# Last tile's mixing step moved to plain fp32, with its PSUM evacuation shared by two engines

A Trainium2 kernel in raw Bass, reviewed for correctness before it was run.

## The reference

~~~python
import numpy as np
import jax
import jax.numpy as jnp
def _softmax(x, axis=-1):
    return jax.nn.softmax(x, axis=axis)
def _gelu(x):
    return jax.nn.gelu(x, approximate=True)
def _silu(x):
    return jax.nn.silu(x)
def _sigmoid(x):
    return jax.nn.sigmoid(x)
def _layernorm(x, axis=-1, eps=1e-05):
    m = jnp.mean(x, axis=axis, keepdims=True)
    v = jnp.var(x, axis=axis, keepdims=True)
    return (x - m) / jnp.sqrt(v + eps)
def _scatter_add(tgt, idx, src, axis=0):
    return tgt.at[idx].add(src)
def _segment_sum(src, seg, n):
    return jax.ops.segment_sum(src, seg, n)
kernel_name = 'mk_cond_resid_d2_seqx_r8_648957'
def setup_inputs(seed: int=0):
    np.random.seed(seed)
    _w = jnp.asarray
    def _rec_inputs():
        import jax
        import jax.numpy as jnp
        _rk = jax.random.key(seed)
        x = -7.109e-05 + 0.9999 * jax.random.normal(jax.random.fold_in(_rk, 1), (64, 32, 512), jnp.float32)
        _lenS = 32 - jax.random.randint(jax.random.fold_in(_rk, 7), (64,), 0, max(1, 32 // 4) + 1, jnp.int32)
        _lenS2 = 32 - jax.random.randint(jax.random.fold_in(_rk, 8), (64,), 0, max(1, 32 // 4) + 1, jnp.int32)
        itok_B_0_15 = jax.random.randint(jax.random.fold_in(_rk, 11), (64,), 0, 16, jnp.int32)
        itok_B_0_23 = jax.random.randint(jax.random.fold_in(_rk, 12), (64,), 0, 24, jnp.int32)
        return (x, itok_B_0_15, itok_B_0_23)
    x, itok_B_0_15, itok_B_0_23 = _rec_inputs()
    def _L0_cond_setup():
        import jax, jax.numpy as jnp
        import numpy as np
        B, C, T = (64, 32, 512)
        S, D = (16, 32)
        key = jax.random.key(seed)
        k1, k2, k3 = jax.random.split(key, 3)
        x = jax.random.normal(k1, (B, C, T), dtype=jnp.float32)
        condition = jax.random.randint(k2, (B,), 0, S, dtype=jnp.int64)
        bound = float(np.sqrt(6.0 / C))
        weights = jax.random.uniform(k3, (S, C, D), dtype=jnp.float32, minval=-bound, maxval=bound)
        return {'x': x, 'condition': condition, 'weights': weights}
    _L0_cond_all = _L0_cond_setup()
    _L0_cond_in = {k: v for k, v in _L0_cond_all.items() if k in ('weights',)}
    del _L0_cond_all
    def _L1_cond_setup():
        import jax, jax.numpy as jnp
        import numpy as np
        R = 16
        ALPHA = 32
        SCALING = ALPHA / R
        SLOTS = 32
        IN_F = 512
        OUT_F = 512
        B, T = (8, 128)
        key = jax.random.key(seed)
        k1, k2, k3, k4, k5, k6 = jax.random.split(key, 6)
        x = jax.random.normal(k1, (B, T, IN_F), dtype=jnp.float32)
        adapter_mapping = jax.random.randint(k2, (B,), 0, SLOTS, dtype=jnp.int32)
        W = jax.random.normal(k3, (OUT_F, IN_F), dtype=jnp.float32) * 0.02
        b = jax.random.normal(k4, (OUT_F,), dtype=jnp.float32) * 0.02
        lora_As = jax.random.normal(k5, (SLOTS, IN_F, R), dtype=jnp.float32) * 0.02
        lora_Bs = jax.random.normal(k6, (SLOTS, R, OUT_F), dtype=jnp.float32) * 0.02
        return {'x': x, 'adapter_mapping': adapter_mapping, 'W': W, 'b': b, 'lora_As': lora_As, 'lora_Bs': lora_Bs}
    _L1_cond_all = _L1_cond_setup()
    _L1_cond_in = {k: v for k, v in _L1_cond_all.items() if k in ('W', 'b', 'lora_As', 'lora_Bs')}
    del _L1_cond_all
    return {'x': x, 'itok_B_0_15': itok_B_0_15, 'itok_B_0_23': itok_B_0_23, 'L0_cond_weights': _L0_cond_in['weights'], 'L1_cond_W': _L1_cond_in['W'], 'L1_cond_b': _L1_cond_in['b'], 'L1_cond_lora_As': _L1_cond_in['lora_As'], 'L1_cond_lora_Bs': _L1_cond_in['lora_Bs']}
def reference(x, itok_B_0_15, itok_B_0_23, L0_cond_weights, L1_cond_W, L1_cond_b, L1_cond_lora_As, L1_cond_lora_Bs):
    import jax
    import jax.numpy as jnp
    def _L0_cond_ref(x, condition, weights):
        import jax, jax.numpy as jnp
        import numpy as np
        B, C, T = (64, 32, 512)
        S, D = (16, 32)
        W = weights[condition]
        return jnp.einsum('bct,bcd->bdt', x, W)
    def _L1_cond_ref(x, adapter_mapping, W, b, lora_As, lora_Bs):
        import jax, jax.numpy as jnp
        import numpy as np
        R = 16
        ALPHA = 32
        SCALING = ALPHA / R
        SLOTS = 32
        IN_F = 512
        OUT_F = 512
        B, T = (8, 128)
        base_out = jnp.einsum('bti,oi->bto', x, W) + b
        A = lora_As[adapter_mapping]
        Bm = lora_Bs[adapter_mapping]
        lora_h = jnp.einsum('bti,bir->btr', x, A)
        lora_out = jnp.einsum('btr,bro->bto', lora_h, Bm)
        return base_out + lora_out * SCALING
    x = x + _L0_cond_ref(x, itok_B_0_15, L0_cond_weights)
    x = x + _L1_cond_ref(x, itok_B_0_23, L1_cond_W, L1_cond_b, L1_cond_lora_As, L1_cond_lora_Bs)
    return x
_drawn_inputs = setup_inputs
def setup_inputs(seed=0):
    import zlib
    import numpy as np
    out = dict(_drawn_inputs(seed))
    spreads = {}
    factors = {'L1_cond_b': 5.712}
    for name, (base, spread) in spreads.items():
        noise = np.random.default_rng([zlib.crc32(name.encode()), seed]).standard_normal(out[name].shape)
        drawn = base * np.exp(spread * noise) if base else spread * noise
        out[name] = jnp.asarray(drawn.astype(out[name].dtype))
    for name, factor in factors.items():
        out[name] = (out[name] * factor).astype(out[name].dtype)
    return out
~~~

## The kernel before

This version passed the check below.

~~~python
from contextlib import ExitStack
import concourse.bass as bass
from concourse import mybir
F32 = mybir.dt.float32
F32R = mybir.dt.float32r
BF16 = mybir.dt.bfloat16
I32 = mybir.dt.int32
U32 = mybir.dt.uint32
ALU = mybir.AluOpType
P = 128
ALPHA = 32
def lora_residual_program(nc, first, xt, ids_row, ids_of_p, w0, bias, lora_a, lora_b, out):
    _, SLOTS_1ST, O = first.shape
    KC = SLOTS_1ST - 2
    TILES = xt.shape[0] + 2
    C, S0, _ = w0.shape
    SLOTS, _, _, R = lora_a.shape
    T = KC * P
    J = P // C
    JR = J * R
    B = TILES * J
    SCALING = float(ALPHA // R)
    WARM_UP = 10
    NX = 3
    NA = 3
    NB = 3
    X0, W_AT, X1 = 0, 1, 1 + KC
    HALF = O // 2
    HJ = J // 2
    AC = HJ * R
    NW = AC + HALF
    WROW = AC + HALF + 2 * AC
    A_AT = (0, AC + HALF)
    MOV = (0, AC)
    H_PS = (0, HALF)
    Z_PS = (AC, 0)
    LAST = TILES - 1
    assert C == 32 and 2 * R == 32 and J == 4 and O == T == 512 and TILES % 2 == 0
    out_rows = out.rearrange("b c t -> (b c) t")
    with ExitStack() as ctx:
        def sb(name, shape, dt):
            return ctx.enter_context(nc.sbuf_tensor(name, shape, dt))
        def sem(name):
            return ctx.enter_context(nc.semaphore(name))
        ident = sb("ident", [P, P], F32)
        own_mask = sb("own_mask", [P, P], F32)
        own_mask0 = sb("own_mask0", [JR, J, C], F32)
        zeros = sb("zeros", [P, P], BF16)
        scratch = sb("scratch", [P, 1], F32)
        ids_sb = sb("ids_sb", [1, 2 * B], I32)
        ids_p_sb = sb("ids_p_sb", [P, TILES + 1], I32)
        r_of_p = sb("r_of_p", [P, 1], F32)
        b_index = sb("b_index", [P, TILES], U32)
        b_index_slot = [sb(f"b_index_slot{s}", [P, 1], U32) for s in range(NB)]
        w0_raw = sb("w0_raw", [C, S0, C], F32)
        m_raw = [sb(f"m_raw{s}", [P, P], F32) for s in range(2)]
        m_hi = [sb(f"m_hi{s}", [P, P], F32R) for s in range(2)]
        m_lo = [sb(f"m_lo{s}", [P, P], F32R) for s in range(2)]
        first_sb = sb("first_sb", [P, KC + 2, O], F32)
        wa = sb("wa", [P, KC, 2, 2, WROW], F32R)
        a_raw = [sb(f"a_raw{s}", [P, J, KC, R], F32) for s in range(NA)]
        a0_sb = sb("a0_sb", [P, KC, JR], F32)
        bias_sb = sb("bias_sb", [P, O], F32)
        b_raw = [sb(f"b_raw{s}", [P, O], F32) for s in range(NB)]
        b_hi = [sb(f"b_hi{s}", [P, O], F32R) for s in range(2)]
        b_lo = [sb(f"b_lo{s}", [P, O], F32R) for s in range(2)]
        x_raw = [sb(f"x_raw{n}", [P, KC, P], F32) for n in range(NX)]
        x_hi = [sb(f"x_hi{s}", [P, KC, P], F32R) for s in range(2)]
        x_lo = [sb(f"x_lo{s}", [P, KC, P], F32R) for s in range(2)]
        h_split = [sb(f"h_split{s}", [P, J, 2, R], F32R) for s in range(2)]
        ht_sb = [sb(f"ht_sb{s}", [P, P], F32R) for s in range(2)]
        ht0_sb = sb("ht0_sb", [JR, P], F32)
        z_hi = [sb(f"z_hi{s}", [P, O], F32R) for s in range(2)]
        z_lo = [sb(f"z_lo{s}", [P, O], F32R) for s in range(2)]
        y_sb = [sb(f"y_sb{s}", [P, O], F32) for s in range(2)]
        z_ps = [ctx.enter_context(nc.psum_tensor(f"z_ps{s}", [P, 2, 512], F32)) for s in range(2)]
        y_ps = [ctx.enter_context(nc.psum_tensor(f"y_ps{s}", [P, 512], F32)) for s in range(2)]
        y_last = ctx.enter_context(nc.psum_tensor("y_last", [P, 512], F32))
        ht_ps = ctx.enter_context(nc.psum_tensor("ht_ps", [P, 512], F32))
        ids_loaded = sem("ids_loaded")
        ids_p_loaded = sem("ids_p_loaded")
        w0_loaded = sem("w0_loaded")
        bias_loaded = sem("bias_loaded")
        first_loaded = [sem(f"first_loaded{n}") for n in range(3)]
        x_loaded = [sem(f"x_loaded{n}") for n in range(NX)]
        a_loaded = [sem(f"a_loaded{s}") for s in range(NA)]
        b_gathered = [sem(f"b_gathered{s}") for s in range(NB)]
        y_stored = [sem(f"y_stored{s}") for s in range(2)]
        zeros_ready = sem("zeros_ready")
        ident_zero = sem("ident_zero")
        ident_ready = sem("ident_ready")
        mask_zero = sem("mask_zero")
        mask0_step = sem("mask0_step")
        mask_ready = sem("mask_ready")
        m_zero = sem("m_zero")
        r_ready = sem("r_ready")
        b_index_ready = sem("b_index_ready")
        b_index_copied = sem("b_index_copied")
        w0_plus_i = sem("w0_plus_i")
        m_raw_ready = sem("m_raw_ready")
        m_hi_ready = sem("m_hi_ready")
        w_plus_i = sem("w_plus_i")
        w_hi_ready = sem("w_hi_ready")
        w_ready = sem("w_ready")
        x_hi_ready = sem("x_hi_ready")
        x_ready = sem("x_ready")
        a_hi_ready = sem("a_hi_ready")
        a_ready = sem("a_ready")
        a0_ready = sem("a0_ready")
        b_hi_ready = sem("b_hi_ready")
        b_ready = sem("b_ready")
        m_ready = sem("m_ready")
        main_done = sem("main_done")
        h_hi_ready = sem("h_hi_ready")
        h_ready = sem("h_ready")
        ht_computed = sem("ht_computed")
        ht_ready = sem("ht_ready")
        lora_done = sem("lora_done")
        z_hi_ready = sem("z_hi_ready")
        z_ready = sem("z_ready")
        y_computed = sem("y_computed")
        y_ready = sem("y_ready")
        block = ctx.enter_context(nc.Block())
        def cols(half):
            return slice(half * HALF, (half + 1) * HALF)
        def x_of(u):
            if u < 2:
                return first_sb[:, (X0, X1)[u], :].rearrange("p (k r) -> p k r", k=KC)
            return x_raw[(u - 2) % NX][:, :, :]
        def w_raw(k):
            return first_sb[:, W_AT + k, :]
        def a_half(u, half):
            return a_raw[u % NA][:, half * HJ:(half + 1) * HJ, :, :].rearrange("p j k r -> p k j r")
        def a_place(u, half, lo):
            row, at = (0, A_AT[1] + half * AC) if u == LAST else (half, A_AT[u % 2])
            return wa[:, :, lo, row, at:at + AC].rearrange("p k (j r) -> p k j r", j=HJ)
        def h_of(u):
            if u == LAST:
                return z_ps[1][:, 0, HALF:HALF + 2 * AC].rearrange("p (a j r) -> p a j r", a=2, j=HJ)
            at = H_PS[u % 2]
            return z_ps[u % 2][:, :, at:at + AC].rearrange("p a (j r) -> p a j r", j=HJ)
        def h_part(u, e):
            return h_split[u % 2][:, :, e, :].rearrange("p (a j) r -> p a j r", a=2)
        def z_of(u, half):
            return z_ps[u % 2][:, half, Z_PS[u % 2]:Z_PS[u % 2] + HALF]
        def w_place(k, lo):
            return wa[:, k, lo, :, AC:AC + HALF]
        def w_whole(k):
            return w_raw(k).rearrange("p (a o) -> p a o", a=2)
        @block.sync
        def _(sp):
            adapters = [sp.alloc_register(f"adapter{j}") for j in range(J)]
            def load_first(n):
                at = slice(2 * n, 2 * n + 2)
                sp.dma_start(first_sb[:, at, :], first[:, at, :]).then_inc(first_loaded[n], 16)
            def load_x(u):
                if u >= 2 + NX:
                    sp.wait_ge(x_ready, u - NX)
                sp.dma_start(x_raw[(u - 2) % NX][:, :, :], xt[u - 2]).then_inc(x_loaded[(u - 2) % NX], 16)
            def load_a(u):
                if u == NA:
                    sp.wait_ge(a0_ready, 1)
                elif u > NA:
                    sp.wait_ge(a_ready, 2 * (u - NA))
                sp.load(adapters, ids_sb[0:1, u * J:(u + 1) * J])
                for j in range(J):
                    slot = sp.snap(adapters[j], min_val=0, max_val=SLOTS - 1)
                    sp.dma_start(a_raw[u % NA][:, j:j + 1, :, :].rearrange("p j k r -> p j (k r)"),
                                 lora_a[bass.ds(slot, 1)].rearrange("s p k r -> p s (k r)")
                                 ).then_inc(a_loaded[u % NA], 16)
            def store_y(u):
                sp.wait_ge(y_ready, u + 1)
                sp.dma_start(out_rows[u * P:(u + 1) * P, :], y_sb[u % 2][:, :]).then_inc(y_stored[u % 2], 16)
            for n in range(3):
                load_first(n)
            sp.wait_ge(ids_loaded, 16)
            load_a(1)
            load_x(2)
            sp.dma_start(w0_raw[:, :, :], w0).then_inc(w0_loaded, 16)
            load_a(2)
            load_x(3)
            sp.dma_start(bias_sb[:, :], bias.rearrange("(a o) -> a o", a=1).broadcast_to([P, O])
                         ).then_inc(bias_loaded, 16)
            load_x(4)
            for u in range(1, TILES):
                if u + 2 < TILES:
                    load_a(u + 2)
                if u + 4 < TILES:
                    load_x(u + 4)
                if u >= 2:
                    store_y(u - 2)
            store_y(LAST - 1)
            for half in range(2):
                sp.wait_ge(y_ready, LAST + 1 + half)
                sp.dma_start(out_rows[LAST * P:(LAST + 1) * P, cols(half)],
                             y_sb[LAST % 2][:, cols(half)]).then_inc(y_stored[LAST % 2], 16)
            sp.wait_ge(y_stored[0], 16 * (TILES // 2))
            sp.wait_ge(y_stored[1], 16 * (TILES // 2 + 1))
        @block.gpsimd
        def _(pool):
            pool.memset(ident[:, :], 0.0).then_inc(ident_zero, 1)
            for s in range(2):
                pool.memset(m_raw[s][:, :], 0.0).then_inc(m_zero, 1)
            pool.wait_ge(ident_zero, 1)
            pool.affine_select(out=ident[:, :], in_=ident[:, :], compare_op=ALU.not_equal, fill=1.0,
                               base=0, pattern=[[-1, P]], channel_multiplier=1).then_inc(ident_ready, 1)
            pool.memset(own_mask0[:, :, :], SCALING).then_inc(mask0_step, 1)
            pool.wait_ge(mask0_step, 1)
            pool.affine_select(out=own_mask0[:, :, :], in_=own_mask0[:, :, :], compare_op=ALU.is_ge, fill=0.0,
                               base=0, pattern=[[-R, J], [0, C]], channel_multiplier=1).then_inc(mask0_step, 1)
            pool.wait_ge(mask0_step, 2)
            pool.affine_select(out=own_mask0[:, :, :], in_=own_mask0[:, :, :], compare_op=ALU.is_ge, fill=0.0,
                               base=R - 1, pattern=[[R, J], [0, C]], channel_multiplier=-1).then_inc(mask0_step, 1)
            pool.wait_ge(ids_p_loaded, 16)
            pool.tensor_copy(r_of_p[:, :], ids_p_sb[:, TILES:TILES + 1]).then_inc(r_ready, 1)
            pool.wait_ge(r_ready, 1)
            pool.tensor_scalar(b_index[:, :], ids_p_sb[:, 0:TILES], float(R), r_of_p[:, 0:1],
                               ALU.mult, ALU.add).then_inc(b_index_ready, 1)
            pool.wait_ge(b_index_ready, 1)
            def gather_b(u):
                s = u % NB
                if u >= NB:
                    pool.wait_ge(b_gathered[s], 16 * (u // NB))
                if u == NB:
                    pool.wait_ge(lora_done, 2)
                elif u > NB:
                    pool.wait_ge(b_ready, u - NB)
                pool.tensor_copy(b_index_slot[s][:, :], b_index[:, u:u + 1]).then_inc(b_index_copied, 1)
                pool.wait_ge(b_index_copied, u + 1)
                pool.indirect_dma_start(
                    b_raw[s][:, :], None, lora_b.rearrange("s r o -> (s r) o"),
                    bass.IndirectOffsetOnAxis(ap=b_index_slot[s][:, 0:1], axis=0)).then_inc(b_gathered[s], 16)
            def split_m(u):
                s = u % 2
                pool.wait_ge(m_raw_ready, u + 1)
                if u >= 2:
                    pool.wait_ge(y_computed, u - 1)
                pool.tensor_copy(m_hi[s][:, :], m_raw[s][:, :]).then_inc(m_hi_ready, 1)
                pool.wait_ge(m_hi_ready, u + 1)
                pool.tensor_tensor(m_lo[s][:, :], m_raw[s][:, :], m_hi[s][:, :], ALU.subtract).then_inc(m_ready, 1)
            for u in range(NB):
                gather_b(u)
            for u in range(TILES):
                split_m(u)
                if u + NB < TILES:
                    gather_b(u + NB)
        @block.scalar
        def _(act):
            act.dma_start(ids_sb[:, :], ids_row).then_inc(ids_loaded, 16)
            act.dma_start(ids_p_sb[:, :], ids_of_p).then_inc(ids_p_loaded, 16)
            act.wait_ge(zeros_ready, 1)
            act.copy(scratch[:, :], zeros[:, 0:1])
            adapters0 = [act.alloc_register(f"adapter0_{j}") for j in range(J)]
            act.wait_ge(ids_loaded, 16)
            act.load(adapters0, ids_sb[0:1, 0:J])
            for j in range(J):
                slot = act.snap(adapters0[j], min_val=0, max_val=SLOTS - 1)
                act.dma_start(a_raw[0][:, j:j + 1, :, :].rearrange("p j k r -> p j (k r)"),
                              lora_a[bass.ds(slot, 1)].rearrange("s p k r -> p s (k r)")
                              ).then_inc(a_loaded[0], 16)
            conds = [act.alloc_register(f"cond{j}") for j in range(J)]
            def build_m(u):
                s = u % 2
                if u >= 2:
                    act.wait_ge(m_ready, u - 1)
                act.load(conds, ids_sb[0:1, B + u * J:B + (u + 1) * J])
                slots = [act.snap(conds[j], min_val=0, max_val=S0 - 1) for j in range(J)]
                for j in range(J):
                    q = slice(j * C, (j + 1) * C)
                    last = act.copy(m_raw[s][q, q], w0_raw[:, bass.ds(slots[j], 1), :])
                last.then_inc(m_raw_ready, 1)
            def round_x(u):
                if u == 1:
                    act.wait_ge(first_loaded[2], 16)
                else:
                    act.wait_ge(x_loaded[(u - 2) % NX], 16 * ((u - 2) // NX + 1))
                if u >= 3:
                    act.wait_ge(main_done, u - 1)
                act.copy(x_hi[u % 2][:, :, :], x_of(u)).then_inc(x_hi_ready, 1)
            def round_w(k):
                act.wait_ge(w_plus_i, k + 1)
                act.copy(w_place(k, 0), w_whole(k)).then_inc(w_hi_ready, 1)
            def round_a(u):
                act.wait_ge(a_loaded[u % NA], 16 * J * (u // NA + 1))
                if u >= 3:
                    act.wait_ge(main_done, u - 1)
                for half in range(2):
                    act.copy(a_place(u, half, 0), a_half(u, half)).then_inc(a_hi_ready, 1)
            def round_b(u):
                act.wait_ge(b_gathered[u % NB], 16 * (u // NB + 1))
                if u >= 3:
                    act.wait_ge(lora_done, 2 * (u - 1))
                act.copy(b_hi[u % 2][:, :], b_raw[u % NB][:, :]).then_inc(b_hi_ready, 1)
            def round_h(u):
                act.wait_ge(main_done, u + 1)
                if u >= 3:
                    act.wait_ge(ht_computed, u - 2)
                act.copy(h_part(u, 0), h_of(u)).then_inc(h_hi_ready, 1)
            def round_z(u, half):
                act.wait_ge(lora_done, 2 * u + half + 1)
                if u >= 2:
                    act.wait_ge(y_computed, u - 1)
                act.copy(z_hi[u % 2][:, cols(half)], z_of(u, half)).then_inc(z_hi_ready, 1)
            round_w(0)
            round_w(1)
            act.wait_ge(a_loaded[0], 16 * J)
            act.copy(a0_sb[:, :, :].rearrange("p k (j r) -> p k j r", j=J),
                     a_raw[0][:, :, :, :].rearrange("p j k r -> p k j r")).then_inc(a0_ready, 1)
            round_w(2)
            round_x(1)
            round_a(1)
            round_w(KC - 1)
            act.wait_ge(m_zero, 2)
            for u in range(1, TILES):
                if u >= 2:
                    round_h(u - 1)
                if u < LAST:
                    round_x(u + 1)
                    round_a(u + 1)
                round_b(u)
                if u == 1:
                    act.wait_ge(w0_plus_i, 1)
                build_m(u - 1)
                if u == LAST:
                    build_m(u)
                    round_h(u)
                for half in range(2):
                    round_z(u - 1, half)
            for half in range(2):
                round_z(LAST, half)
        @block.vector
        def _(dve):
            nc.vector.memset(zeros[:, :], 0.0).then_inc(zeros_ready, 1)
            nc.vector.memset(own_mask[:, :], 0.0).then_inc(mask_zero, 1)
            dve.wait_ge(mask_zero, 1)
            for j in range(J):
                q = slice(j * C, (j + 1) * C)
                last = nc.vector.memset(own_mask[q, q], SCALING)
            last.then_inc(mask_ready, 1)
            def rest_x(u):
                dve.wait_ge(x_hi_ready, u)
                nc.vector.tensor_tensor(x_lo[u % 2][:, :, :], x_of(u), x_hi[u % 2][:, :, :],
                                        ALU.subtract).then_inc(x_ready, 1)
            def add_identity(k):
                dve.wait_ge(first_loaded[(W_AT + k) // 2], 16)
                diagonal = w_raw(k)[:, k * P:(k + 1) * P]
                nc.vector.tensor_tensor(diagonal, diagonal, ident[:, :], ALU.add).then_inc(w_plus_i, 1)
            def rest_w(k):
                dve.wait_ge(w_hi_ready, k + 1)
                nc.vector.tensor_tensor(w_place(k, 1), w_whole(k), w_place(k, 0),
                                        ALU.subtract).then_inc(w_ready, 1)
            def rest_a(u):
                for half in range(2):
                    dve.wait_ge(a_hi_ready, 2 * (u - 1) + half + 1)
                    nc.vector.tensor_tensor(a_place(u, half, 1), a_half(u, half), a_place(u, half, 0),
                                            ALU.subtract).then_inc(a_ready, 1)
            def rest_b(u):
                dve.wait_ge(b_hi_ready, u)
                nc.vector.tensor_tensor(b_lo[u % 2][:, :], b_raw[u % NB][:, :], b_hi[u % 2][:, :],
                                        ALU.subtract).then_inc(b_ready, 1)
            def rest_h(u):
                dve.wait_ge(h_hi_ready, u)
                nc.vector.tensor_tensor(h_part(u, 1), h_of(u), h_part(u, 0), ALU.subtract).then_inc(h_ready, 1)
            def mask_ht(u):
                if u == 0:
                    dve.wait_ge(main_done, 1)
                    nc.vector.tensor_tensor(ht0_sb[:, :], ht_ps[0:JR, 0:P],
                                            own_mask0[:, :, :].rearrange("p j c -> p (j c)"),
                                            ALU.mult).then_inc(ht_ready, 1)
                    return
                dve.wait_ge(ht_computed, u)
                nc.vector.tensor_tensor(ht_sb[u % 2][:, :], ht_ps[:, 0:P], own_mask[:, :],
                                        ALU.mult).then_inc(ht_ready, 1)
            def rest_z(u, half):
                dve.wait_ge(z_hi_ready, 2 * u + half + 1)
                nc.vector.tensor_tensor(z_lo[u % 2][:, cols(half)], z_of(u, half), z_hi[u % 2][:, cols(half)],
                                        ALU.subtract).then_inc(z_ready, 1)
            def finish_y(u):
                dve.wait_ge(y_computed, u + 1)
                if u >= 2:
                    dve.wait_ge(y_stored[u % 2], 16 * (u // 2))
                nc.vector.tensor_tensor(y_sb[u % 2][:, :], y_ps[u % 2][:, :], bias_sb[:, :],
                                        ALU.add).then_inc(y_ready, 1)
            dve.wait_ge(ident_ready, 1)
            add_identity(0)
            rest_w(0)
            add_identity(1)
            add_identity(2)
            rest_w(1)
            add_identity(3)
            rest_w(2)
            rest_x(1)
            rest_a(1)
            rest_w(3)
            dve.wait_ge(mask_ready, 1)
            dve.wait_ge(mask0_step, 3)
            for u in range(1, LAST):
                if u >= 2:
                    rest_h(u - 1)
                rest_x(u + 1)
                rest_a(u + 1)
                if u == 1:
                    dve.wait_ge(w0_loaded, 16)
                    nc.vector.tensor_tensor(w0_raw[:, :, :], w0_raw[:, :, :],
                                            ident[0:C, 0:C].rearrange("p (a d) -> p a d", a=1).broadcast_to([C, S0, C]),
                                            ALU.add).then_inc(w0_plus_i, 1)
                mask_ht(u - 1)
                if u == 2:
                    dve.wait_ge(bias_loaded, 16)
                if u >= 2:
                    finish_y(u - 2)
                rest_b(u)
                for half in range(2):
                    rest_z(u - 1, half)
            rest_h(LAST - 1)
            rest_b(LAST)
            mask_ht(LAST - 1)
            finish_y(LAST - 2)
            rest_h(LAST)
            rest_z(LAST - 1, 0)
            rest_z(LAST - 1, 1)
            mask_ht(LAST)
            rest_z(LAST, 0)
            finish_y(LAST - 1)
            rest_z(LAST, 1)
            dve.wait_ge(y_stored[LAST % 2], 16 * (LAST // 2))
            for half in range(2):
                dve.wait_ge(y_computed, LAST + 1 + half)
                nc.vector.tensor_tensor(y_sb[LAST % 2][:, cols(half)], (y_ps[LAST % 2], y_last)[half][:, cols(half)],
                                        bias_sb[:, cols(half)], ALU.add).then_inc(y_ready, 1)
        @block.tensor
        def _(pe):
            pe.wait_ge(zeros_ready, 1)
            for _ in range(WARM_UP):
                nc.tensor.matmul(ht_ps[:, :].rearrange("p (a c) -> p a c", c=P), zeros[:, :],
                                 zeros[:, :].rearrange("p (a c) -> p a c", a=1).broadcast_to([P, 512 // P, P]),
                                 start=True, stop=True)
            def products(u, k, target, moving, first, last):
                s = u % 2
                for lo_x, lo_w in ((0, 0), (0, 1), (1, 0)):
                    done = nc.tensor.matmul(target, (x_lo if lo_x else x_hi)[s][:, k, :], moving(lo_w),
                                            start=first and not lo_x and not lo_w, stop=last and lo_x == 1,
                                            skip_group_check=True)
                return done
            def main_chunk(u, k, half):
                s = u % 2
                if u == 1 and half == 0:
                    pe.wait_ge(w_ready, k + 1)
                return products(u, k, z_ps[s][:, half, 0:NW],
                                lambda lo: wa[:, k, lo, half, MOV[s]:MOV[s] + NW], k == 0, k == KC - 1)
            def wait_main(u):
                pe.wait_ge(x_ready, u)
                pe.wait_ge(a_ready, 2 * u)
                if u >= 2:
                    pe.wait_ge(z_ready, 2 * (u - 1))
            def transpose_h(u):
                pe.wait_ge(h_ready, u)
                nc.tensor.transpose(ht_ps[:, 0:P],
                                    h_split[u % 2][:, :, :, :].rearrange("p j e r -> p (j e r)").bitcast(F32),
                                    ident[:, :]).then_inc(ht_computed, 1)
            def lora(u, half):
                pe.wait_ge(ht_ready, u + 1)
                if u == 0:
                    pe.wait_ge(b_gathered[0], 16)
                    nc.tensor.matmul(z_of(0, half), ht0_sb[:, :], b_raw[0][0:JR, cols(half)], start=False,
                                     stop=True, skip_group_check=True).then_inc(lora_done, 1)
                    return
                pe.wait_ge(b_ready, u)
                for b_part in (b_hi, b_lo):
                    last = nc.tensor.matmul(z_of(u, half), ht_sb[u % 2][:, :], b_part[u % 2][:, cols(half)],
                                            start=False, stop=True, skip_group_check=True)
                last.then_inc(lora_done, 1)
            def mix(u, half=None):
                s = u % 2
                at = slice(0, O) if half is None else cols(half)
                target = (y_last if half == 1 else y_ps[s])[:, at]
                pe.wait_ge(z_ready, 2 * u + (2 if half is None else half + 1))
                pe.wait_ge(m_ready, u + 1)
                if u >= 2:
                    pe.wait_ge(y_ready, u - 1)
                nc.tensor.matmul(target, m_hi[s][:, :], z_hi[s][:, at], start=True, stop=False,
                                 skip_group_check=True)
                nc.tensor.matmul(target, m_lo[s][:, :], z_hi[s][:, at], start=False, stop=False,
                                 skip_group_check=True)
                nc.tensor.matmul(target, m_hi[s][:, :], z_lo[s][:, at], start=False, stop=True,
                                 skip_group_check=True).then_inc(y_computed, 1)
            def first_chunk(k):
                pe.wait_ge(w_plus_i, k + 1)
                for half in range(2):
                    last = nc.tensor.matmul(z_of(0, half), x_of(0)[:, k, :], w_raw(k)[:, cols(half)],
                                            start=k == 0, stop=k == KC - 1, skip_group_check=True)
                return last
            pe.wait_ge(first_loaded[0], 16)
            first_chunk(0)
            first_chunk(1)
            first_chunk(2)
            pe.wait_ge(a0_ready, 1)
            for k in range(KC):
                nc.tensor.matmul(ht_ps[0:JR, 0:P], a0_sb[:, k, :], x_of(0)[:, k, :], start=k == 0,
                                 stop=k == KC - 1, skip_group_check=True)
            first_chunk(3).then_inc(main_done, 1)
            for u in range(1, LAST):
                wait_main(u)
                main_chunk(u, 0, 0)
                main_chunk(u, 0, 1)
                if u >= 2:
                    mix(u - 2)
                    transpose_h(u - 1)
                main_chunk(u, 1, 0)
                main_chunk(u, 1, 1)
                lora(u - 1, 0)
                lora(u - 1, 1)
                main_chunk(u, 2, 0)
                main_chunk(u, 2, 1)
                main_chunk(u, 3, 0)
                main_chunk(u, 3, 1).then_inc(main_done, 1)
            def last_chunk(k, half):
                n = (HALF + 2 * AC, HALF)[half]
                return products(LAST, k, z_ps[1][:, half, 0:n], lambda lo: wa[:, k, lo, half, AC:AC + n],
                                k == 0, k == KC - 1)
            wait_main(LAST)
            last_chunk(0, 0)
            last_chunk(1, 0)
            mix(LAST - 2)
            transpose_h(LAST - 1)
            last_chunk(2, 0)
            last_chunk(3, 0).then_inc(main_done, 1)
            lora(LAST - 1, 0)
            lora(LAST - 1, 1)
            last_chunk(0, 1)
            last_chunk(1, 1)
            transpose_h(LAST)
            last_chunk(2, 1)
            lora(LAST, 0)
            mix(LAST - 1)
            last_chunk(3, 1)
            lora(LAST, 1)
            mix(LAST, 0)
            mix(LAST, 1)
def kernel(**inputs):
    import numpy as _np
    import concourse.bacc as _bacc
    from concourse import mybir as _mybir
    from concourse.bass_utils import run_bass_kernel_spmd as _run
    x = _np.asarray(inputs["x"])
    B, C, T = x.shape
    J, KC = P // C, T // P
    TILES = B // J
    cond = _np.asarray(inputs["itok_B_0_15"])
    adapter = _np.asarray(inputs["itok_B_0_23"])
    w0 = _np.asarray(inputs["L0_cond_weights"])
    lora_a = _np.asarray(inputs["L1_cond_lora_As"])
    R = lora_a.shape[2]
    xt = x.reshape(TILES, P, KC, P).transpose(0, 3, 2, 1)
    wt = _np.asarray(inputs["L1_cond_W"]).T.reshape(KC, P, -1).transpose(1, 0, 2)
    ids_of_p = _np.repeat(adapter.reshape(TILES, J).T, C, axis=0)
    ids_of_p[:, 0] = adapter[_np.arange(P) // R % J]
    laid = {
        "first": _np.concatenate([xt[0].reshape(P, 1, T), wt, xt[1].reshape(P, 1, T)], axis=1),
        "xt": xt[2:],
        "ids_row": _np.concatenate([adapter, cond]).astype(_np.int32).reshape(1, 2 * B),
        "ids_of_p": _np.concatenate([ids_of_p, (_np.arange(P) % R).reshape(P, 1)], axis=1).astype(_np.int32),
        "w0": w0.transpose(1, 0, 2),
        "bias": _np.asarray(inputs["L1_cond_b"]),
        "lora_a": lora_a.reshape(-1, KC, P, R).transpose(0, 2, 1, 3),
        "lora_b": _np.asarray(inputs["L1_cond_lora_Bs"]),
    }
    nc = _bacc.Bacc("TRN2", target_bir_lowering=False, num_devices=1)
    arrays, args = {}, []
    for name in laid:
        a = _np.ascontiguousarray(laid[name])
        arrays[f"in_{name}"] = a
        args.append(nc.dram_tensor(f"in_{name}", a.shape, _mybir.dt.from_np(a.dtype), kind="ExternalInput").ap())
    args.append(nc.dram_tensor("out", x.shape, _mybir.dt.float32, kind="ExternalOutput").ap())
    lora_residual_program(nc, *args)
    r = _run(nc, [arrays], core_ids=[0])
    return r.results[0]["out"]
~~~

## The change

The change shortens the tail of the pipeline. For the last tile, the hi/lo split of the intermediate `z` and of the mixing matrix is dropped: `z` is copied whole into a new fp32 buffer `z_sb`, and each output half is one fp32 matmul against `m_raw`. The Scalar engine copies the first half and a quarter of the columns, and the Vector engine copies the last quarter, so the second half leaves PSUM sooner. `mix(LAST - 1)` also moves ahead of the last tile's first LoRA product to fill the Tensor engine's wait.

~~~diff
--- before.py
+++ after.py
@@ -71,8 +71,9 @@
         ht_sb = [sb(f"ht_sb{s}", [P, P], F32R) for s in range(2)]
         ht0_sb = sb("ht0_sb", [JR, P], F32)
         z_hi = [sb(f"z_hi{s}", [P, O], F32R) for s in range(2)]
         z_lo = [sb(f"z_lo{s}", [P, O], F32R) for s in range(2)]
+        z_sb = sb("z_sb", [P, O], F32)
         y_sb = [sb(f"y_sb{s}", [P, O], F32) for s in range(2)]
         z_ps = [ctx.enter_context(nc.psum_tensor(f"z_ps{s}", [P, 2, 512], F32)) for s in range(2)]
         y_ps = [ctx.enter_context(nc.psum_tensor(f"y_ps{s}", [P, 512], F32)) for s in range(2)]
         y_last = ctx.enter_context(nc.psum_tensor("y_last", [P, 512], F32))
@@ -117,8 +118,9 @@
         ht_ready = sem("ht_ready")
         lora_done = sem("lora_done")
         z_hi_ready = sem("z_hi_ready")
         z_ready = sem("z_ready")
+        z_copied = sem("z_copied")
         y_computed = sem("y_computed")
         y_ready = sem("y_ready")
         block = ctx.enter_context(nc.Block())
         def cols(half):
@@ -239,9 +241,9 @@
                 pool.wait_ge(m_hi_ready, u + 1)
                 pool.tensor_tensor(m_lo[s][:, :], m_raw[s][:, :], m_hi[s][:, :], ALU.subtract).then_inc(m_ready, 1)
             for u in range(NB):
                 gather_b(u)
-            for u in range(TILES):
+            for u in range(LAST):
                 split_m(u)
                 if u + NB < TILES:
                     gather_b(u + NB)
         @block.scalar
@@ -325,10 +327,12 @@
                     build_m(u)
                     round_h(u)
                 for half in range(2):
                     round_z(u - 1, half)
-            for half in range(2):
-                round_z(LAST, half)
+            act.wait_ge(lora_done, 2 * LAST + 1)
+            act.copy(z_sb[:, cols(0)], z_of(LAST, 0)).then_inc(z_copied, 1)
+            act.wait_ge(lora_done, 2 * LAST + 2)
+            act.copy(z_sb[:, HALF:HALF + HALF // 2], z_of(LAST, 1)[:, 0:HALF // 2]).then_inc(z_copied, 1)
         @block.vector
         def _(dve):
             nc.vector.memset(zeros[:, :], 0.0).then_inc(zeros_ready, 1)
             nc.vector.memset(own_mask[:, :], 0.0).then_inc(mask_zero, 1)
@@ -419,11 +423,11 @@
             rest_h(LAST)
             rest_z(LAST - 1, 0)
             rest_z(LAST - 1, 1)
             mask_ht(LAST)
-            rest_z(LAST, 0)
             finish_y(LAST - 1)
-            rest_z(LAST, 1)
+            dve.wait_ge(lora_done, 2 * LAST + 2)
+            nc.vector.tensor_copy(z_sb[:, HALF + HALF // 2:O], z_of(LAST, 1)[:, HALF // 2:HALF]).then_inc(z_copied, 1)
             dve.wait_ge(y_stored[LAST % 2], 16 * (LAST // 2))
             for half in range(2):
                 dve.wait_ge(y_computed, LAST + 1 + half)
                 nc.vector.tensor_tensor(y_sb[LAST % 2][:, cols(half)], (y_ps[LAST % 2], y_last)[half][:, cols(half)],
@@ -469,21 +473,29 @@
                 for b_part in (b_hi, b_lo):
                     last = nc.tensor.matmul(z_of(u, half), ht_sb[u % 2][:, :], b_part[u % 2][:, cols(half)],
                                             start=False, stop=True, skip_group_check=True)
                 last.then_inc(lora_done, 1)
-            def mix(u, half=None):
+            def mix(u):
                 s = u % 2
-                at = slice(0, O) if half is None else cols(half)
-                target = (y_last if half == 1 else y_ps[s])[:, at]
-                pe.wait_ge(z_ready, 2 * u + (2 if half is None else half + 1))
+                pe.wait_ge(z_ready, 2 * u + 2)
                 pe.wait_ge(m_ready, u + 1)
                 if u >= 2:
                     pe.wait_ge(y_ready, u - 1)
-                nc.tensor.matmul(target, m_hi[s][:, :], z_hi[s][:, at], start=True, stop=False,
+                nc.tensor.matmul(y_ps[s][:, :], m_hi[s][:, :], z_hi[s][:, :], start=True, stop=False,
                                  skip_group_check=True)
-                nc.tensor.matmul(target, m_lo[s][:, :], z_hi[s][:, at], start=False, stop=False,
+                nc.tensor.matmul(y_ps[s][:, :], m_lo[s][:, :], z_hi[s][:, :], start=False, stop=False,
                                  skip_group_check=True)
-                nc.tensor.matmul(target, m_hi[s][:, :], z_lo[s][:, at], start=False, stop=True,
+                nc.tensor.matmul(y_ps[s][:, :], m_hi[s][:, :], z_lo[s][:, :], start=False, stop=True,
+                                 skip_group_check=True).then_inc(y_computed, 1)
+            def mix_last(half):
+                pe.wait_ge(m_raw_ready, LAST + 1)
+                if half == 0:
+                    pe.wait_ge(z_copied, 1)
+                    pe.wait_ge(y_ready, LAST - 1)
+                else:
+                    pe.wait_ge(z_copied, 3)
+                nc.tensor.matmul((y_ps[LAST % 2], y_last)[half][:, cols(half)], m_raw[LAST % 2][:, :],
+                                 z_sb[:, cols(half)], start=True, stop=True,
                                  skip_group_check=True).then_inc(y_computed, 1)
             def first_chunk(k):
                 pe.wait_ge(w_plus_i, k + 1)
                 for half in range(2):
@@ -530,14 +542,14 @@
             last_chunk(0, 1)
             last_chunk(1, 1)
             transpose_h(LAST)
             last_chunk(2, 1)
+            mix(LAST - 1)
             lora(LAST, 0)
-            mix(LAST - 1)
             last_chunk(3, 1)
             lora(LAST, 1)
-            mix(LAST, 0)
-            mix(LAST, 1)
+            mix_last(0)
+            mix_last(1)
 def kernel(**inputs):
     import numpy as _np
     import concourse.bacc as _bacc
     from concourse import mybir as _mybir
~~~

## The check

The check is the build for the chip, then a run in the instruction-level simulator with its race detector on. The run must end, and the outputs must be finite and agree with the reference within bounds. The ways it can end:

A. it passes
B. a data race: two accesses to the same memory (SBUF, PSUM or DRAM) that nothing orders, a PSUM bank conflict among them
C. a semaphore race: a wait that different increments can meet, or an increment or clear that is not ordered with a wait and can change what the wait sees
D. deadlock or hang: instructions wait on each other for ever, whether the build finds the cycle, the simulator stops, or the run times out
E. NaN or inf turns up in an output or on the way
F. wrong values: finite, but they differ from the reference by more than the check allows
G. a read of memory that was never written or still holds another tile's data, or an access out of bounds
H. the build refuses the kernel: no space, an operand or instruction that the hardware rules do not allow, or a check of the builder such as low-precision accumulation
I. the chip stops the program with an error

## The review, before the run

Here TILES = 16, LAST = 15, HALF = 256.

**`z_copied`, the least trusted place.** Two engines raise it.
- The Scalar engine adds 1 after copying columns 0:256 (gated by `lora_done` ≥ 31) and 1 after columns 256:384 (≥ 32).
- The Vector engine adds 1 after columns 384:512. It waits for `lora_done` ≥ 32 and nothing from the Scalar copies.

`mix_last(0)` does `pe.wait_ge(z_copied, 1)` and then reads `z_sb[:, cols(0)]`. That wait is meant for the Scalar engine's first increment, but the Vector increment can meet it equally well. If the Scalar engine is late, the Tensor engine reads columns 0:256 before they are written.

No other wait closes this.
- `m_raw_ready` ≥ 16 comes from `build_m(15)`, which precedes the copies.
- `y_ready` ≥ 14 comes from `finish_y(13)`.

In ordinary timing the Scalar copy probably wins, because `last_chunk(3, 1)` and `lora(LAST, 1)` lie between 31 and 32. That is luck, not order. The second wait, `z_copied` ≥ 3, needs all three increments and is sound. Every other counter with intermediate thresholds, such as `z_ready`, `y_ready`, `lora_done` and `a_ready`, has one producing engine.

**PSUM bank of `z_of(LAST, 1)`.** This is `z_ps[1][:, 1, 0:256]`, one bank on all 128 partitions. Both engines are released by the same `lora_done` value of 32. The Scalar engine then reads columns 0:128 while the Vector engine reads 128:256, with nothing between them.

The Trainium skill's page "PSUM — Partial Sum Buffer" says that any two engines on one bank and quadrant collide, two reads included. Elsewhere the code avoids this. `round_z` and `rest_z` on one half are chained by `z_hi_ready`, and different halves use different banks. Whether the detector counts two reads is uncertain; if it does, it may report this first.

**Other PSUM accesses.** While the Scalar engine reads `z_of(LAST, 0)`, the Tensor engine writes bank 1 of `z_ps[1]`. `rest_h(LAST)` reads bank 0 earlier, and `lora(LAST, 0)` follows it through `ht_ready` ≥ 16. `mix_last(0)` writes `y_ps[1]` after `finish_y(13)` (`y_ready` ≥ 14). `y_last` has no earlier use.

**`m_raw[1]`.** `build_m(15)` waits for `m_ready` ≥ 14, which is `split_m(13)`, its last reader. The Tensor engine reads it after `m_raw_ready` ≥ 16. The off-diagonal zeros come from the Pool memsets, ordered through `m_zero`.

**Counts after the removals.**
- `m_ready` ends at 15, and `mix(14)` needs 15.
- `z_ready` and `z_hi_ready` end at 30, and `mix(14)` needs `z_ready` ≥ 30.
- `y_computed` reaches 17, matching the waits for 16 and 17.
- `range(LAST)` on Pool still issues every gather, since `u + NB < TILES` stops at u = 12.

**Deadlock.** `mix(14)` now precedes `lora(LAST, 0)`. It needs `rest_z(14, 1)`, which follows `rest_h(15)` and so `main_done` ≥ 16, raised earlier by `last_chunk(3, 0)`. `mask_ht(15)` needs `transpose_h(15)`, also issued earlier. `finish_y(14)` needs only `mix(14)`. There is no cycle.

**Space, shapes, dtypes.** `z_sb` adds 2 KiB per partition to under 100 KiB. The new matmuls are fp32 by fp32 with 256 columns in one bank. The three copies tile 0:512 exactly, so no column stays unwritten.

**Numerics.** Plain fp32 replaces the three-term split, so precision should not suffer.

Chances: A 0.18, B 0.30, C 0.47, D 0.01, E 0.01, F 0.01, G 0.01, H 0.01, I 0.00.

Forecast: C.

## The result

The version failed with a semaphore race.

~~~text
SemaphoreRace: DVE (I-2013) increments semaphore 150:z_copied from 1 to 2 and is not ordered after PE (I-2704)'s wait for it >= 1, which can be met by Activation (I-1693) (incremented it to 1) and also by this update: on hardware the wait may pass after either.
~~~

## The repair

A later version passed the same check. Against the failing version:

~~~diff
--- before.py
+++ after.py
@@ -328,10 +328,9 @@
                     round_h(u)
                 for half in range(2):
                     round_z(u - 1, half)
-            act.wait_ge(lora_done, 2 * LAST + 1)
-            act.copy(z_sb[:, cols(0)], z_of(LAST, 0)).then_inc(z_copied, 1)
-            act.wait_ge(lora_done, 2 * LAST + 2)
-            act.copy(z_sb[:, HALF:HALF + HALF // 2], z_of(LAST, 1)[:, 0:HALF // 2]).then_inc(z_copied, 1)
+            for half in range(2):
+                act.wait_ge(lora_done, 2 * LAST + half + 1)
+                act.copy(z_sb[:, cols(half)], z_of(LAST, half)).then_inc(z_copied, 1)
         @block.vector
         def _(dve):
             nc.vector.memset(zeros[:, :], 0.0).then_inc(zeros_ready, 1)
@@ -425,8 +424,6 @@
             rest_z(LAST - 1, 1)
             mask_ht(LAST)
             finish_y(LAST - 1)
-            dve.wait_ge(lora_done, 2 * LAST + 2)
-            nc.vector.tensor_copy(z_sb[:, HALF + HALF // 2:O], z_of(LAST, 1)[:, HALF // 2:HALF]).then_inc(z_copied, 1)
             dve.wait_ge(y_stored[LAST % 2], 16 * (LAST // 2))
             for half in range(2):
                 dve.wait_ge(y_computed, LAST + 1 + half)
@@ -488,11 +485,9 @@
                                  skip_group_check=True).then_inc(y_computed, 1)
             def mix_last(half):
                 pe.wait_ge(m_raw_ready, LAST + 1)
+                pe.wait_ge(z_copied, half + 1)
                 if half == 0:
-                    pe.wait_ge(z_copied, 1)
                     pe.wait_ge(y_ready, LAST - 1)
-                else:
-                    pe.wait_ge(z_copied, 3)
                 nc.tensor.matmul((y_ps[LAST % 2], y_last)[half][:, cols(half)], m_raw[LAST % 2][:, :],
                                  z_sb[:, cols(half)], start=True, stop=True,
                                  skip_group_check=True).then_inc(y_computed, 1)
~~~

## Which parts matter

Each of these was run through the same check:

- only the part of the repair at lines 331 to 334 (from `act.wait_ge(lora_done, 2 * LAST + 1)`) of the failing version: failed with a semaphore race, as before
- only the part of the repair at lines 428 to 429 (from `dve.wait_ge(lora_done, 2 * LAST + 2)`) of the failing version: deadlocked ("DeadlockException: Deadlock detected! / simulate(): machine quiescent with 10 timeline(s) still parked — deadlock: /   core 0 I-2016: parked on SemWait { wait: SyncWait { sync_type: semaphore, id: 151, ant_name: Some("y_computed"), wait_mode: sem_ge_imm, wait_value: Some(17), wait_reg: None }, receive_overhead_ns: 7 }")
- only the part of the repair at lines 491 to 495 (from `if half == 0:`) of the failing version: failed with a semaphore race, as before
- the repair without its part at lines 331 to 334 (from `act.wait_ge(lora_done, 2 * LAST + 1)`) of the failing version: read memory that it had not written, or went out of bounds ("RuntimeError: Attempt to read data for sbuf tensor z_sb (id: 55) accessed memory that's partially uninitialized")
- the repair without its part at lines 428 to 429 (from `dve.wait_ge(lora_done, 2 * LAST + 2)`) of the failing version: failed with a semaphore race, as before
- the repair without its part at lines 491 to 495 (from `if half == 0:`) of the failing version: deadlocked ("DeadlockException: Deadlock detected! / simulate(): machine quiescent with 10 timeline(s) still parked — deadlock: /   core 0 I-2016: parked on SemWait { wait: SyncWait { sync_type: semaphore, id: 151, ant_name: Some("y_computed"), wait_mode: sem_ge_imm, wait_value: Some(17), wait_reg: None }, receive_overhead_ns: 7 }")

## Why

**The fault.** Three increments of `z_copied` come from two engines. The Scalar engine adds 1 after `act.copy(z_sb[:, cols(0)], z_of(LAST, 0))` and 1 after its copy of columns 256:384. The Vector engine adds 1 after `nc.vector.tensor_copy(z_sb[:, HALF + HALF // 2:O], ...)`.

`mix_last(0)` has `pe.wait_ge(z_copied, 1)` and then reads columns 0:256. The count 1 is meant to say that the Scalar engine's first copy is done. A count does not say who raised it, so the Vector increment can stand in for it.

**The order of events.** LAST is 15. The first Scalar copy is released by `lora_done` ≥ 31. The Vector copy is released by `lora_done` ≥ 32, which `lora(LAST, 1)` raises. That call precedes `mix_last(0)` in the Tensor engine's program, so the Vector increment may arrive before, during or after the wait. Nothing orders it behind the Scalar engine's first copy either.

In the simulated run the Scalar engine raised the count to 1 and the Vector engine raised it from 1 to 2. The detector reports that the wait for ≥ 1 could have been met by either.

**What the repair does.** The three parts work together, and the runs separate their roles.

- Removing the Vector copy (lines 428 to 429) ends the race. Every run that kept those lines failed with a semaphore race, and no run without them reported one. Alone, though, it leaves two increments against `pe.wait_ge(z_copied, 3)`. In program order, `mix_last(1)` is the Tensor engine's last step. The Vector engine's last loop, at `half` = 1, waits for `y_computed` ≥ 17. By the code, the Tensor engine waits for a third `z_copied` that never comes, and the Vector engine waits for the `y_computed` that `mix_last(1)` would raise. The tool prints only the second wait.
- Changing the thresholds to `half + 1` (lines 491 to 495) matches the two increments that remain. Without this part the run deadlocks in the same way. On its own it still races.
- Letting the Scalar engine copy all 256 columns of each half (lines 331 to 334) replaces the columns 384:512 that the Vector engine had written. Without this part `z_sb` is read partially uninitialized. On its own it still races.

This is a cure. One engine now raises `z_copied`, in program order: 1 means columns 0:256 are written, and 2 means the rest are too.

**Not involved.** The shorter `range(LAST)` loop on Pool, the move of `mix(LAST - 1)`, the fp32 product with `m_raw`, and the `m_raw_ready` and `y_ready` waits all stay in the version that passed.

**Not settled.** In the failing version the two engines also read halves of `z_of(LAST, 1)`, in one PSUM bank, both released by `lora_done` ≥ 32. The repair removes that as well. No run shows whether the checker objects to it, since every run that kept the Vector copy ended with the semaphore race. Keeping the shared copy with a separate semaphore for the Vector engine was not run, and it would leave this bank question open.

## On a chip

Yes, it could: if the Vector increment lands before the Scalar engine's first copy is done, the Tensor engine can multiply unwritten or half-written columns 0:256 of `z_sb` and the last tile can come out wrong; this rests on the code, and the simulated run had the Scalar increment first. Separately, the Trainium skill's page "PSUM — Partial Sum Buffer" says two engines reading one bank and quadrant at once raise an error and mostly get wrong data, which the two copies of `z_of(LAST, 1)`, both released by `lora_done` ≥ 32, invite.

## The review in hindsight

The review chose the right letter and named the wait that the tool names. The step that decided it was listing each increment of `z_copied` by engine with its release value (31, 32 and 32), then asking which of them could meet `pe.wait_ge(z_copied, 1)`. It also looked for another wait that would restore the order, in `m_raw_ready` and `y_ready`, and found none. Its guess that the Scalar copy would win in ordinary timing agrees with the message, where Activation raised the count to 1, and it rightly did not count that as order.

Its second candidate, the shared PSUM bank, stays open because no run isolates it.

Two small inaccuracies did not affect the outcome. "`finish_y(14)` needs only `mix(14)`" leaves out that function's wait on `y_stored`, which the code shows as `dve.wait_ge(y_stored[u % 2], 16 * (u // 2))`. The statement that every other counter with intermediate thresholds has one producing engine misses `a_loaded[0]`, which DMAs issued from the Scalar engine and later from the Sync engine raise; there `sp.wait_ge(a0_ready, 1)` in `load_a(3)` puts the later ones behind the Scalar engine's first wait on it.

## What to carry to other kernels

When work is divided between two engines that raise one semaphore, list the increments by engine and check every wait below the full total. If a different engine's increment can meet that wait, the count no longer says which data are ready. When an increment is taken away, recount every threshold and check that its data are still written by someone: the partial repairs here that took the Vector increment away deadlocked or read unwritten memory. If the divided work reads PSUM, also check that the two engines are not released into the same bank and quadrant.
